# A change to a kernel

A Trainium2 kernel in raw Bass. Each change is traced through the code before it is run; then its result is given, and at the end why.

## The inputs

From the reference program:

~~~python
kernel_name = 'mk_audio_tower_d1_tok_audfeat1024_r4_bd32a4'
~~~

The reference program's inputs, by name, type and shape:

~~~text
x: float32 [16, 375, 256]
L0_tok_W: float32 [512, 256]
L0_tok_b: float32 [256]
L0_ffn_sim_matrix: float32 [256, 8]
L0_ffn_gates: float32 [8]
L0_ffn_q_proj: float32 [8, 256, 128]
L0_ffn_k_proj: float32 [8, 256, 128]
L0_ffn_v_proj: float32 [8, 256, 128]
L0_ffn_o_proj: float32 [8, 128, 256]
~~~

## The kernel

This version passes the check below. Parts that the changes do not touch are left out, as marked.

~~~python
import math
from contextlib import ExitStack
import concourse.bass as bass
from concourse import mybir
P = 128
ALU = mybir.AluOpType
ACT = mybir.ActivationFunctionType
F32 = mybir.dt.float32
F16 = mybir.dt.float16
AX_X = mybir.AxisListType.X
X_SCALE = 2.0 ** 6
LN_SCALE = 2.0 ** 11
W_SCALE = 2.0 ** 8
# ... lines 14 to 16 left out
COS_EPS = 1e-8
NORM_EPS = 1e-12
MASKED = -1e30
def audio_tower_kernel(nc, x, tok_w, tok_b, sim_matrix, gates, q_proj, k_proj, v_proj, o_proj, out):
    B, T1, C = x.shape
    T = T1 - 1
    E, _, D = q_proj.shape
    NT = -(-T // P)
    TP = NT * P
    LAST = T - (NT - 1) * P
    NC = C // P
    PAIRS = NT * E // 2
# ... lines 29 to 32 left out
    SCORE_SCALE = 1.0 / (Q_SCALE * Q_SCALE * math.sqrt(D))
    LOG_P = math.log(P_SCALE)
    with ExitStack() as ctx:
        def sb(name, shape, dt=F32):
            return ctx.enter_context(nc.sbuf_tensor(name, shape, dt))
        def sem(name):
            return ctx.enter_context(nc.semaphore(name))
        h = sb("h", [P, B, NT, C])
        w_qkv = sb("w_qkv", [P, 2, 3, NC, E, D], F16)
        w_o = sb("w_o", [P, 2, E * C], F16)
        w_tok = sb("w_tok", [P, 2, NC, C], F16)
# ... lines 44 to 46 left out
        causal = sb("causal", [P, TP])
        lower = sb("lower", [P, E, E])
        sig = sb("sig", [P, E])
        p_half = sb("p_half", [P, NT])
        m_half = sb("m_half", [P, NT])
        ones = sb("ones", [P, P])
# ... lines 53 to 67 stand in the diff
        xs = [part(region_b, n * NT * C, NT, C) for n in (0, 1)]
        xhl = [sb(f"xhl{n}", [P, 2, NT, C], F16) for n in (1, 2)]
        xT = [sb(f"xT{n}", [P, 2, NC, TP], F16) for n in (1, 2)]
        rnorm_row = sb("rnorm_row", [P, TP])
        inv_norms = part(region_a, 0, NT, TP)
        cosine = part(region_a, NT * TP, NT, T)
        exp1 = part(region_a, 2 * NT * TP, NT, T)
        exp1_hl = sb("exp1_hl", [P, 2, NT, TP], F16)
# ... lines 76 to 78 left out
        hx_scaled = part(region_b, 2 * NT * C, NT, C)
        hx = part(region_b, 3 * NT * C, NT, C)
# ... lines 81 to 88 left out
        xm = sb("xm", [P, E, 2 * NC, TP], F16)
        qT = sb("qT", [P, 2, TP], F16)
        kT = sb("kT", [P, 2, TP], F16)
        vT = sb("vT", [P, 2, TP], F16)
        v_tok = sb("v_tok", [P, 2, NT, D], F16)
        scores = region_a[:, 3 * NT * TP:3 * NT * TP + PW]
        row_max = sb("row_max", [P, NT])
        neg_max = sb("neg_max", [P, NT])
        exp2 = sb("exp2", [P, PW])
        exp2_hl = sb("exp2_hl", [P, 2, PW], F16)
        sum2 = sb("sum2", [P, NT])
        sum2_scaled = sb("sum2_scaled", [P, NT])
        inv_sum2 = sb("inv_sum2", [P, NT])
# ... lines 102 to 107 stand in the diff
        stage_tok = part(region_b, E * C, 2, NC, C)
        stage_sim = sb("stage_sim", [P, 4, NC, E])
        sim_norm = sb("sim_norm", [P, 4, E])
        gate_tmp = sb("gate_tmp", [P, 3, E])
        read_x = sb("read_x", [B, C])
        read_xT = sb("read_xT", [P, NC, B])
        read_bias = sb("read_bias", [B, C])
        read_row = sb("read_row", [B, C])
        d_read = nc.dram_tensor("d_read", [B * C], F32, kind="Internal").ap()
        d_rnorm = nc.dram_tensor("d_rnorm", [B, TP], F32, kind="Internal").ap()
        d_mask = nc.dram_tensor("d_mask", [B, E * TP], F16, kind="Internal").ap()
        bank = [ctx.enter_context(nc.psum_tensor(f"bank{i}", [P, 512], F32)) for i in range(8)]
        qkv_bank = [bank[0], bank[1], bank[5]]
        out_bank = [bank[2], bank[3]]
        work = [bank[4], bank[5]]
        turn = [bank[6], bank[7]]
        def as16(b, n):
            return b[:, 0:n // 2].bitcast(F16)
# ... lines 126 to 155 left out
        s_turned1_lo = sem("turned1_lo")
        s_T1_hi = sem("T1_hi")
        s_T1_lo = sem("T1_lo")
        s_rn_stored = sem("rn_stored")
        s_rn_loaded = sem("rn_loaded")
        s_invn_ready = sem("invn_ready")
        s_dots_done = sem("dots_done")
        s_cos_ready = sem("cos_ready")
        s_exp1_full = sem("exp1_full")
        s_exp1_hi = sem("exp1_hi")
        s_exp1_lo = sem("exp1_lo")
        s_sum1_s = sem("sum1_s")
        s_sum1_i = sem("sum1_i")
        s_att_done = sem("att_done")
# ... lines 170 to 217 left out
        s_ao_hi = sem("ao_hi")
        s_ao_lo = sem("ao_lo")
        s_sum2_s = sem("sum2_s")
        s_sum2_i = sem("sum2_i")
# ... lines 222 to 227 stand in the diff
        s_pool_passed = sem("pool_passed")
        s_dve_passed = sem("dve_passed")
        s_sp_passed = sem("sp_passed")
        LOADS = 2
# ... lines 232 to 251 left out
        def later(b):
            return not isinstance(b, int) or b > 0
        block = ctx.enter_context(nc.Block())
        @block.sync
        def _(sp):
            def load(b, par, waits):
                if waits:
                    sp.wait_ge(s_in_turned, (b - 1) * NC).then_inc(s_sp_passed, 1)
# ... lines 260 to 262 left out
                sp.dma_start(xin[0:LAST, par, NT - 1, :], x[b, 1 + (NT - 1) * P:T1, :]).then_inc(sem_in, 16)
            sp.dma_start(read_x[:, :], x[:, 0, :]).then_inc(s_small_loaded, 16)
            sp.dma_start(stage_tok[:, :, :, :],
                         tok_w.rearrange("(g c p) n -> p g c n", g=2, c=NC)).then_inc(s_tok_loaded, 16)
            sp.wait_ge(s_zeroed, 1).then_inc(s_sp_passed, 1)
            load(0, 0, False)
            load(1, 1, False)
            sp.dma_start(read_bias[:, :], tok_b.partition_broadcast(B)).then_inc(s_small_loaded, 16)
            sp.dma_start(gate_tmp[:, 0, :], gates.partition_broadcast(P)).then_inc(s_small_loaded, 16)
            for c in range(NC):
                sp.dma_start(stage_sim[:, 0, c, :], sim_matrix[c * P:(c + 1) * P, :]).then_inc(s_small_loaded, 16)
            sp.wait_ge(s_setup_dve, 3).then_inc(s_sp_passed, 1)
            sp.dma_start(d_read.rearrange("(b c) -> b c", c=C), read_row[:, :]).then_inc(s_read_stored, 16)
            sp.wait_ge(s_read_stored, 16).then_inc(s_sp_passed, 1)
            sp.dma_start(read_add[:, :, :].rearrange("p b c -> p (b c)"),
                         d_read.partition_broadcast(P)).then_inc(s_read_loaded, 16)
            with sp.Fori(2, B - 1, 2) as i:
# ... lines 280 to 286 stand in the diff
                if g is not None:
                    sp.wait_ge(s_rnorm1, g + 1).then_inc(s_sp_passed, 1)
                    sp.dma_start(d_rnorm[g, :].rearrange("(p t) -> p t", p=P), small[0][:, 5, :]).then_inc(s_rn_stored, 16)
                    sp.wait_ge(s_rn_stored, 16 * (g + 1)).then_inc(s_sp_passed, 1)
                    if later(g):
                        sp.wait_ge(s_invn_ready, NT * g).then_inc(s_sp_passed, 1)
                    sp.dma_start(rnorm_row[:, :], d_rnorm[g, :].partition_broadcast(P)).then_inc(s_rn_loaded, 16)
                if f is not None:
                    sp.wait_ge(s_mask_row, f + 1).then_inc(s_sp_passed, 1)
                    sp.dma_start(d_mask[f, :].rearrange("(e t) -> e t", e=E), maskT[:, :]).then_inc(s_mask_stored, 16)
                    sp.wait_ge(s_mask_stored, 16 * (f + 1)).then_inc(s_sp_passed, 1)
                    if later(f):
                        sp.wait_ge(s_xm_ready, E * f).then_inc(s_sp_passed, 1)
                    sp.dma_start(mask_all[:, :, :].rearrange("p e t -> p (e t)"),
# ... lines 301 to 305 left out
            sp.wait_ge(s_stored, 16 * NT * B).then_inc(s_sp_passed, 1)
        @block.gpsimd
        def _(pool):
            g = nc.gpsimd
            g.memset(ident[:, :], 0.0).then_inc(s_setup_pool, 1)
            pool.wait_ge(s_setup_pool, 1).then_inc(s_pool_passed, 1)
            g.affine_select(out=ident[:, :], in_=ident[:, :], compare_op=ALU.not_equal, fill=1.0, base=0,
                            pattern=[[-1, P]], channel_multiplier=1).then_inc(s_setup_pool, 1)
            pool.wait_ge(s_setup_pool, 2).then_inc(s_pool_passed, 1)
# ... lines 315 to 325 left out
            pool.wait_ge(s_setup_pool, 3).then_inc(s_pool_passed, 1)
# ... lines 327 to 330 left out
            pool.wait_ge(s_setup_dve, 5).then_inc(s_pool_passed, 1)
            g.tensor_tensor(sim_norm[:, 1, :], sim_norm[:, 0, :],
                            p_half[:, 0:1].broadcast_to([P, E]), ALU.pow).then_inc(s_setup_pool, 1)
            def norm_rows(n, b, scale, floor):
                sm, v, chain = small[n], moments[n][:, :, 1], (s_pool1, s_pool2)[n]
                per = 5
                pool.wait_ge((s_moments1, s_moments2)[n], NT * (b + 1)).then_inc(s_pool_passed, 1)
                g.tensor_scalar(sm[:, 0, :], v, LN_EPS, None, ALU.add).then_inc(chain, 1)
                pool.wait_ge(chain, per * b + 1).then_inc(s_pool_passed, 1)
                g.tensor_tensor(sm[:, 1, :], sm[:, 0, :], m_half[:, :], ALU.pow).then_inc(chain, 1)
                pool.wait_ge(chain, per * b + 2).then_inc(s_pool_passed, 1)
                g.tensor_scalar(sm[:, 4, :], sm[:, 1, :], LN_SCALE, None, ALU.mult).then_inc((s_scale1, s_scale2)[n], 1)
                g.tensor_tensor(sm[:, 2, :], v, sm[:, 1, :], ALU.mult).then_inc(chain, 1)
                pool.wait_ge(chain, per * b + 3).then_inc(s_pool_passed, 1)
                g.tensor_tensor(sm[:, 3, :], sm[:, 2, :], sm[:, 1, :], ALU.mult).then_inc(chain, 1)
                pool.wait_ge(chain, per * b + 4).then_inc(s_pool_passed, 1)
                g.tensor_scalar(sm[:, 2, :], sm[:, 3, :], C * scale, floor * scale, ALU.mult, ALU.max).then_inc(chain, 1)
                pool.wait_ge(chain, per * b + 5).then_inc(s_pool_passed, 1)
                if n == 0 and later(b):
                    pool.wait_ge(s_rn_stored, 16 * b).then_inc(s_pool_passed, 1)
                    pool.wait_ge(s_invn_ready, NT * b).then_inc(s_pool_passed, 1)
                g.tensor_tensor(sm[:, 5, :], sm[:, 2, :], m_half[:, :], ALU.pow).then_inc((s_rnorm1, s_rnorm2)[n], 1)
            def low_1(b):
                pool.wait_ge(s_hi1, b + 1).then_inc(s_pool_passed, 1)
                if later(b):
                    pool.wait_ge(s_att_done, NT * b).then_inc(s_pool_passed, 1)
                g.tensor_tensor(xhl[0][:, 1, :, :], xs[0][:, :, :], xhl[0][:, 0, :, :],
                                ALU.subtract).then_inc(s_lo1, 1)
            def route_weights(b):
                at = [0]
                per = 6
                def after(ins):
                    ins.then_inc(s_weigh_pool, 1)
                    at[0] += 1
                    pool.wait_ge(s_weigh_pool, per * b + at[0]).then_inc(s_pool_passed, 1)
                mask = lg[:, 8, :, :]
                pool.wait_ge(s_mask_ready, 2 * (b + 1)).then_inc(s_pool_passed, 1)
                after(g.tensor_tensor(lg[:, 9, :, :], lg[:, 4, :, :], mask, ALU.mult))
                after(g.tensor_scalar(lg[:, 7, :, :], mask, -1.0, 1e9, ALU.add, ALU.mult))
                after(g.tensor_tensor(lg[:, 9, :, :], lg[:, 9, :, :], lg[:, 7, :, :], ALU.add))
                pool.wait_ge(s_weigh_dve, 3 * b + 1).then_inc(s_pool_passed, 1)
                after(g.tensor_tensor(lg[:, 6, :, :], lg[:, 9, :, :],
                                      row3[:, 2, :].unsqueeze(2).broadcast_to([P, NT, E]), ALU.subtract))
                pool.wait_ge(s_weigh_dve, 3 * b + 3).then_inc(s_pool_passed, 1)
                after(g.tensor_tensor(lg[:, 9, :, :], lg[:, 7, :, :],
# ... lines 376 to 381 stand in the diff
                        pool.wait_ge(s_h2_ready, NT * f).then_inc(s_pool_passed, 1)
# ... lines 383 to 392 stand in the diff
                        pool.wait_ge(s_pT_lo_turned, n).then_inc(s_pool_passed, 1)
                    for i in range(NT):
                        sl = slice(S_OFF[i], S_OFF[i] + KEYS[i])
                        last = g.tensor_tensor(exp2_hl[:, 1, sl], exp2[:, sl], exp2_hl[:, 0, sl], ALU.subtract)
                    last.then_inc(s_exp2_lo, 1)
                if f is not None:
                    norm_rows(1, f, LN_SCALE ** 4, NORM_EPS * NORM_EPS)
                if g1 is not None:
# ... lines 401 to 408 stand in the diff
        @block.scalar
        def _(act):
            a = nc.scalar
            for n, w in enumerate((q_proj, k_proj, v_proj)):
# ... lines 413 to 418 left out
            a.activation(w_tok[:, 0, :, :], stage_tok[:, 0, :, :], ACT.Copy, scale=W_SCALE).then_inc(s_wsplit_hi, 1)
            def split_in(b, par):
                for c in range(NC):
# ... lines 422 to 424 left out
                    a.activation(xinT[:, par, 0, c, :], turn[c][:, 0:TP], ACT.Copy, scale=X_SCALE).then_inc(s_in_hi, 1)
            def gelu(b, par):
                act.wait_ge(s_pre_ready, 2 * (b + 1))
                a.activation(h[:, b, 0:NT - 1, :], pre[:, par, 0:NT - 1, :], ACT.Gelu)
                a.activation(h[0:LAST, b, NT - 1, :], pre[0:LAST, par, NT - 1, :], ACT.Gelu).then_inc(s_h_ready, 1)
# ... lines 430 to 437 left out
            for n in range(3):
                a.activation(w_qkv[:, 0, n, :, :, :], stage_qkv[:, n, :, :, :], ACT.Copy,
                             scale=W_SCALE).then_inc(s_wsplit_hi, 1)
            act.wait_ge(s_wo_loaded, 16)
            a.activation(w_o[:, 0, :], stage_o[:, :], ACT.Copy, scale=W_SCALE).then_inc(s_wsplit_hi, 1)
            act.wait_ge(s_setup_dve, 7)
            a.activation(w_sim[:, :, 0, :], stage_sim[:, 3, :, :], ACT.Copy).then_inc(s_wsplit_hi, 1)
            act.wait_ge(s_small_loaded, N_SMALL)
            a.activation(gate_tmp[:, 1, :], gate_tmp[:, 0, :], ACT.Exp, scale=-1.0).then_inc(s_wsplit_hi, 1)
            def high(n, b):
                act.wait_ge((s_xs1, s_xs2)[n], NT * (b + 1))
                if later(b):
                    act.wait_ge((s_att_done, s_turned2_hi)[n], (NT, 1)[n] * b)
                a.activation(xhl[n][:, 0, :, :], xs[n][:, :, :], ACT.Copy).then_inc((s_hi1, s_hi2)[n], 1)
            def head_high(dst, src, done, count, ready, waits, scale):
                act.wait_ge(done, count)
                for q, v in waits:
                    act.wait_ge(q, v)
# ... lines 456 to 467 stand in the diff
                            act.wait_ge(s_exp1_lo, NT * f)
                            act.wait_ge(s_att_done, NT * f)
                            act.wait_ge(s_sum1_s, f)
                        a.activation(exp1[:, t, :], cosine[:, t, :], ACT.Exp, bias=log_p[:, :],
                                     scale=1.0 / (LN_SCALE * LN_SCALE),
                                     accum_out=sum1[:, t:t + 1]).then_inc(s_exp1_full, 1)
                        a.activation(exp1_hl[:, 0, t, 0:T], cosine[:, t, :], ACT.Exp, bias=log_p[:, :],
                                     scale=1.0 / (LN_SCALE * LN_SCALE)).then_inc(s_exp1_hi, 1)
                if n is not None:
                    act.wait_ge(s_scores_out, NT * (n + 1))
                    a.activation(neg_max[:, :], row_max[:, :], ACT.Identity, bias=log_p[:, :],
                                 scale=-SCORE_SCALE).then_inc(s_negmax_ready, 1)
                    act.wait_ge(s_negmax_ready, n + 1)
                    if later(n):
# ... lines 482 to 484 left out
                    for i in range(NT):
                        sl = slice(S_OFF[i], S_OFF[i] + KEYS[i])
                        a.activation(exp2[:, sl], scores[:, sl], ACT.Exp, bias=neg_max[:, i:i + 1],
                                     scale=SCORE_SCALE, accum_out=sum2[:, i:i + 1]).then_inc(s_exp2_full, 1)
                        a.activation(exp2_hl[:, 0, sl], scores[:, sl], ACT.Exp, bias=neg_max[:, i:i + 1],
                                     scale=SCORE_SCALE).then_inc(s_exp2_hi, 1)
                    act.wait_ge(s_pT_hi_turned, n + 1)
                    if later(n):
                        act.wait_ge(s_pv_done, n)
                    a.activation(pT[:, 0, :], as16(turn[1], PW), ACT.Copy).then_inc(s_pT_hi, 1)
                    head_high(aoT, out_bank[1], s_pv_done, n + 1, s_ao_hi,
                              [(s_pair_done, PAIRS * n)] if later(n) else [], 1.0 / (P_SCALE * Q_SCALE))
                if f is not None:
                    high(1, f)
                if m is not None:
                    head_high(qT, qkv_bank[0], s_q_done, m + 1, s_q_hi,
                              [(s_scores_done, NT * m)] if later(m) else [], qkv_out)
                if f is not None:
                    act.wait_ge(s_turned2_hi, f + 1)
                    if later(f):
# ... lines 505 to 522 stand in the diff
            pipeline(act, step)
        @block.vector
        def _(dve):
            v = nc.vector
            v.memset(xin[96:P, :, NT - 1, :], 0.0).then_inc(s_zeroed, 1)
            v.memset(h[96:P, :, NT - 1, :], 0.0).then_inc(s_zeroed, 1)
            dve.wait_ge(s_wsplit_hi, 1)
            v.scalar_tensor_tensor(w_tok[:, 1, :, :].rearrange("p c n -> p (c n)"),
                                   stage_tok[:, 0, :, :].rearrange("p c n -> p (c n)"), W_SCALE,
                                   w_tok[:, 0, :, :].rearrange("p c n -> p (c n)"),
                                   ALU.mult, ALU.subtract).then_inc(s_wsplit_lo, 1)
# ... lines 534 to 536 left out
            v.tensor_tensor(stage_sim[:, 1, :, :], stage_sim[:, 0, :, :], stage_sim[:, 0, :, :],
                            ALU.mult).then_inc(s_setup_dve, 1)
            dve.wait_ge(s_setup_pe, 2)
            v.tensor_tensor(read_row[:, :], bank[2][0:B, 0:C], read_bias[:, :], ALU.add).then_inc(s_setup_dve, 1)
# ... lines 541 to 543 left out
            def split_low(b, par):
                for c in range(NC):
                    dve.wait_ge(s_in_hi, NC * b + c + 1)
                    v.scalar_tensor_tensor(xinT[:, par, 1, c, :], turn[c][:, 0:TP], X_SCALE, xinT[:, par, 0, c, :],
                                           ALU.mult, ALU.subtract).then_inc(s_in_lo, 1)
            def add_read(b, par):
# ... lines 550 to 552 left out
                for lo, n, src in ((0, NT - 1, tok_bank[par][0]), (NT - 1, 1, tok_bank[par][1])):
                    v.scalar_tensor_tensor(
                        pre[:, par, lo:lo + n, :], src[:, 0:n * C].rearrange("p (t c) -> p t c", t=n),
                        1.0 / (X_SCALE * W_SCALE), read_add[:, b, :].unsqueeze(1).broadcast_to([P, n, C]),
                        ALU.mult, ALU.add).then_inc(s_pre_ready, 1)
# ... lines 558 to 566 left out
            v.tensor_scalar(sim_norm[:, 2, :], sim_norm[:, 1, :], NORM_EPS, 1.0 / LN_SCALE, ALU.max,
                            ALU.mult).then_inc(s_setup_dve, 1)
# ... lines 569 to 571 left out
            v.tensor_tensor(stage_sim[:, 3, :, :], stage_sim[:, 0, :, :],
                            sim_norm[:, 3, :].unsqueeze(1).broadcast_to([P, NC, E]), ALU.mult).then_inc(s_setup_dve, 1)
            for n in range(3):
                dve.wait_ge(s_wsplit_hi, n + 2)
                v.scalar_tensor_tensor(w_qkv[:, 1, n, :, :, :].rearrange("p c e d -> p (c e d)"),
                                       stage_qkv[:, n, :, :, :].rearrange("p c e d -> p (c e d)"), W_SCALE,
                                       w_qkv[:, 0, n, :, :, :].rearrange("p c e d -> p (c e d)"),
                                       ALU.mult, ALU.subtract).then_inc(s_wsplit_lo, 1)
            dve.wait_ge(s_wsplit_hi, 5)
            v.scalar_tensor_tensor(w_o[:, 1, :], stage_o[:, :], W_SCALE, w_o[:, 0, :],
                                   ALU.mult, ALU.subtract).then_inc(s_wsplit_lo, 1)
            dve.wait_ge(s_wsplit_hi, 6)
            v.tensor_tensor(w_sim[:, :, 1, :], stage_sim[:, 3, :, :], w_sim[:, :, 0, :],
                            ALU.subtract).then_inc(s_wsplit_lo, 1)
            dve.wait_ge(s_wsplit_hi, 7)
            v.tensor_scalar(gate_tmp[:, 2, :], gate_tmp[:, 1, :], 1.0, None, ALU.add).then_inc(s_setup_dve, 1)
            dve.wait_ge(s_setup_dve, 8)
            v.reciprocal(sig[:, :], gate_tmp[:, 2, :]).then_inc(s_setup_dve, 1)
            def norm_stats(n, b):
# ... lines 591 to 593 left out
                for t in range(NT):
                    dve.wait_ge(st, NT * b + t + 1).then_inc(s_dve_passed, 1)
                    v.bn_aggr(moments[n][:, t, :], stats[n][:, t, :]).then_inc(mo, 1)
            def norm_apply(n, b):
                dve.wait_ge((s_scale1, s_scale2)[n], b + 1)
                if later(b):
                    dve.wait_ge((s_lo1, s_lo2)[n], b)
                if n == 0 and later(b):
                    dve.wait_ge(s_hx_ready, b).then_inc(s_dve_passed, 1)
                for t in range(NT):
                    v.tensor_scalar(xs[n][:, t, :], h[:, b, t, :], moments[n][:, t, 0:1], small[n][:, 4, t:t + 1],
                                    ALU.subtract, ALU.mult).then_inc((s_xs1, s_xs2)[n], 1)
            def head_low(dst, src, hi, count, ready, scale):
                dve.wait_ge(hi, count)
                v.scalar_tensor_tensor(dst[:, 1, 0:T], src[:, 0:T], scale, dst[:, 0, 0:T],
                                       ALU.mult, ALU.subtract).then_inc(ready, 1)
            qkv_out = 1.0 / (LN_SCALE * W_SCALE) * Q_SCALE
# ... lines 611 to 622 stand in the diff
                    ins.then_inc(s_route_dve, 1)
                    at[0] += 1
                    dve.wait_ge(s_route_dve, RP * b + at[0])
                L, M = lg[:, 2, :, :], lg[:, 3, :, :]
                square = [x.rearrange("p t (a b) -> p t a b", a=E) for x in (cmp[:, k, :, :] for k in range(4))]
# ... lines 628 to 630 left out
                v.tensor_copy(logit_parts[:, :, :].rearrange("p t e -> p (t e)"),
                              turn[0][:, 0:NT * 2 * E]).then_inc(s_logits_out, 1)
                dve.wait_ge(s_logits_out, b + 1)
                after(v.tensor_tensor(lg[:, 0, :, :], logit_parts[:, :, 0:E], logit_parts[:, :, E:2 * E], ALU.add))
# ... lines 635 to 657 left out
                v.tensor_tensor(mask16[:, :, :], lg[:, 0, :, :], M, ALU.add).then_inc(s_mask_ready, 1)
                v.tensor_tensor(lg[:, 8, :, :], lg[:, 0, :, :], M, ALU.add).then_inc(s_mask_ready, 1)
                assert at[0] == RP
            def mask_tokens(b, e):
# ... lines 662 to 665 left out
                if later(b):
                    dve.wait_ge(s_v_done, E * (b - 1) + e + 1)
                v.tensor_tensor(xm[:, e, :, 0:T], xT[1][:, :, :, 0:T].rearrange("p a c t -> p (a c) t"),
                                mask_all[:, e, 0:T].unsqueeze(1).broadcast_to([P, 2 * NC, T]),
                                ALU.mult).then_inc(s_xm_ready, 1)
            def step(i, g1, f, m, n):
                def pairs(a, b):
                    if n is not None:
# ... lines 674 to 682 stand in the diff
                        if t == 0 and later(f):
# ... lines 684 to 691 stand in the diff
                            dve.wait_ge(s_negmax_ready, n).then_inc(s_dve_passed, 1)
                        v.tensor_tensor_reduce(scores[:, S_OFF[i]:S_OFF[i] + KEYS[i]], out_bank[i % 2][:, 0:KEYS[i]],
                                               causal[:, TP - P - i * P:TP - P - i * P + KEYS[i]], 1.0, -3e38,
                                               ALU.add, ALU.max, row_max[:, i:i + 1]).then_inc(s_scores_out, 1)
                if g1 is not None:
                    norm_stats(0, g1)
                if n is not None:
                    dve.wait_ge(s_v_turned, n + 1)
                    if later(n):
                        dve.wait_ge(s_pv_done, n)
                    v.tensor_copy(v_tok[:, :, :, :].rearrange("p a t d -> p (a t d)"),
                                  as16(turn[0], 2 * NT * D)).then_inc(s_v_tok_ready, 1)
                if f is not None:
                    dve.wait_ge(s_exp1_full, NT * (f + 1))
                    v.tensor_scalar(sum1_scaled[:, :], sum1[:, :], LN_SCALE, None, ALU.mult).then_inc(s_sum1_s, 1)
                    dve.wait_ge(s_sum1_s, f + 1)
                    v.reciprocal(inv_sum1[:, :], sum1_scaled[:, :]).then_inc(s_sum1_i, 1)
                    dve.wait_ge(s_sum1_i, f + 1).then_inc(s_dve_passed, 1)
                    dve.wait_ge(s_hx_ready, f + 1).then_inc(s_dve_passed, 1)
                    for t in range(NT):
                        dve.wait_ge(s_att_done, NT * f + t + 1)
                        v.scalar_tensor_tensor(h[:, f, t, :], work[(t + 1) % 2][:, 0:C], inv_sum1[:, t:t + 1],
                                               hx[:, t, :], ALU.mult, ALU.add).then_inc(s_h2_ready, 1)
                    dve.wait_ge(s_h2_ready, NT * (f + 1)).then_inc(s_dve_passed, 1)
                    norm_stats(1, f)
                if n is not None:
                    dve.wait_ge(s_pT_lo_turned, n + 1)
                    v.tensor_copy(pT[:, 1, :], as16(turn[0], PW)).then_inc(s_pT_lo, 1)
                if f is not None:
                    norm_apply(1, f)
                if n is not None:
                    head_low(aoT, out_bank[1], s_ao_hi, n + 1, s_ao_lo, 1.0 / (P_SCALE * Q_SCALE))
                    v.tensor_scalar(sum2_scaled[:, :], sum2[:, :], W_SCALE / P_SCALE, None,
                                    ALU.mult).then_inc(s_sum2_s, 1)
                if f is not None:
# ... lines 727 to 729 left out
                    v.tensor_tensor(xhl[1][:, 1, :, :], xs[1][:, :, :], xhl[1][:, 0, :, :],
                                    ALU.subtract).then_inc(s_lo2, 1)
                if n is not None:
# ... lines 733 to 735 left out
                    v.tensor_tensor(out_w[:, :, :], route_w[:, n, :, :],
                                    inv_sum2[:, :].unsqueeze(2).broadcast_to([P, NT, E]),
                                    ALU.mult).then_inc(s_out_w_ready, 1)
                    dve.wait_ge(s_out_w_ready, n + 1)
                if m is not None:
                    head_low(qT, qkv_bank[0], s_q_hi, m + 1, s_q_lo, qkv_out)
                if f is not None:
                    dve.wait_ge(s_turned2_lo, f + 1)
                    v.tensor_copy(xT[1][:, 1, :, :].rearrange("p c t -> p (c t)"),
                                  as16(turn[1], NC * TP)).then_inc(s_T2_lo, 1)
# ... lines 746 to 753 left out
                if f is not None:
                    dve.wait_ge(s_route_exp, f + 1)
                    v.tensor_reduce(row3[:, 3, :], lg[:, 7, :, :], AX_X, ALU.add).then_inc(s_weigh_dve, 1)
                    dve.wait_ge(s_weigh_dve, 3 * f + 2)
                    v.reciprocal(row3[:, 4, :], row3[:, 3, :]).then_inc(s_weigh_dve, 1)
                if g1 is not None:
                    norm_apply(0, g1)
# ... lines 761 to 774 stand in the diff
                        pairs(6 + e, 7 + e)
                    if f is not None:
                        mask_tokens(f, e)
                    if e == E - 2 and m is not None:
# ... lines 779 to 783 left out
        def _(pe):
# ... lines 785 to 862 left out
            def dots(f, t, m=None):
                if t == 1 and m is not None and later(m):
                    pe.wait_ge(s_v_lo, m)
                if t == 0:
                    pe.wait_ge(s_T1_hi, f + 1)
                    pe.wait_ge(s_T1_lo, f + 1)
                    if later(f):
                        pe.wait_ge(s_h2_ready, NT * f)
                if t == 2:
                    pe.wait_ge(s_cos_ready, NT * f + 1)
# ... lines 873 to 876 left out
            def attend(f, t):
                if t == 0:
                    pe.wait_ge(s_exp1_lo, NT * (f + 1))
                    pe.wait_ge(s_cos_ready, NT * (f + 1))
# ... lines 881 to 886 left out
            def logits(f):
                pe.wait_ge(s_T2_hi, f + 1)
                pe.wait_ge(s_T2_lo, f + 1)
                for t in range(NT):
                    dst = turn[0][:, t * 2 * E:(t + 1) * 2 * E]
                    for c in range(NC):
                        t_.matmul(dst, xT[1][:, 0, c, t * P:(t + 1) * P], w_sim[:, c, :, :].rearrange("p a e -> p (a e)"),
                                  start=(c == 0), stop=False, skip_group_check=True)
                    for c in range(NC):
                        last = t_.matmul(dst[:, 0:E], xT[1][:, 1, c, t * P:(t + 1) * P], w_sim[:, c, 0, :],
                                         start=False, stop=(c == NC - 1), skip_group_check=True)
                last.then_inc(s_logits_done, 1)
            def turn_mask(f):
                pe.wait_ge(s_mask_ready, 2 * (f + 1))
                pe.wait_ge(s_T2_lo, f + 1)
                for t in range(NT):
                    last = t_.transpose(as16(turn[1], TP)[0:E, t * P:(t + 1) * P], mask16[:, t, :], ident16[:, :])
                last.then_inc(s_mask_turned, 1)
            def score(n, i):
                if i == 0:
# ... lines 907 to 913 stand in the diff
                              [kT[:, p, 0:KEYS[i]] for p in range(2)], True, True, s_scores_done)
            def turn_v(n):
                pe.wait_ge(s_v_hi, n + 1)
                pe.wait_ge(s_v_lo, n + 1)
                for p in range(2):
                    for t in range(NT):
                        last = t_.transpose(as16(turn[0], 2 * NT * D)[:, (p * NT + t) * D:(p * NT + t + 1) * D],
                                            vT[:, p, t * P:(t + 1) * P], ident16[:, :])
                last.then_inc(s_v_turned, 1)
            def turn_probs(n):
# ... lines 924 to 926 left out
                for p, dst, done in ((0, turn[1], s_pT_hi_turned), (1, turn[0], s_pT_lo_turned)):
                    for i in range(NT):
                        for j in range(i + 1):
                            at = PT_OFF[j] + (i - j) * P
                            last = t_.transpose(as16(dst, PW)[:, at:at + P],
                                                exp2_hl[:, p, S_OFF[i] + j * P:S_OFF[i] + (j + 1) * P], ident16[:, :])
                    last.then_inc(done, 1)
            def probs_v(n):
                pe.wait_ge(s_pT_hi, n + 1)
                pe.wait_ge(s_pT_lo, n + 1)
                for j in range(NT):
                    nq = T - j * P
                    split_product(out_bank[1][:, j * P:T], [v_tok[:, p, j, :] for p in range(2)],
                                  [pT[:, p, PT_OFF[j]:PT_OFF[j] + nq] for p in range(2)], j == 0, j == NT - 1,
                                  s_pv_done if j == NT - 1 else None)
            def pair(n, p):
                t, q = p // (E // 2), p % (E // 2)
                if p == 0:
# ... lines 945 to 953 stand in the diff
                def F(fn, *a):
                    if f is not None:
                        fn(f, *a)
                def M(*us):
                    if m is not None:
                        for u in us:
                            unit(m, u // E, u % E)
# ... lines 961 to 963 left out
                if f is not None:
                    pe.wait_ge(s_hi1, f + 1)
                    if later(f):
# ... lines 967 to 986 left out
                M(4)
                for t in range(NT):
                    F(attend, t)
                M(5)
                N(turn_probs)
                M(6)
                N(probs_v)
                M(7, 8)
                if f is not None:
                    pe.wait_ge(s_hi2, f + 1)
# ... lines 997 to 1009 stand in the diff
                N(pair, 3)
                M(14)
                N(pair, 4)
                M(15)
                N(pair, 5)
                for k in range(6):
                    M(16 + k)
                    N(pair, 6 + k)
                M(22, 23)
# ... lines 1019 to 1023 left out
def kernel(**inputs):
# ... lines 1025 to 1034 left out
    B, T1, C = inputs['x'].shape
# ... lines 1036 to 1040 left out
~~~

## The check

Each version is built for the chip and then run in the instruction-level simulator with its race detector on. The run must end, and the outputs must be finite and agree with the reference within bounds. A version can fail by a data race, a semaphore race, a deadlock, NaN or inf, wrong values, a read of memory that it has not written, or a refusal by the build. The simulator fills memory that was never written with NaN and refuses most reads of bytes that still belong to an earlier tile.

## Change 1, to the kernel above

~~~diff
--- before.py
+++ after.py
@@ -53,15 +53,16 @@
         log_p = sb("log_p", [P, 1])
         region_a = sb("region_a", [P, max(B * C, 3 * NT * TP + PW)])
         region_b = sb("region_b", [P, 4 * NT * C])
+        region_c = sb("region_c", [P, 4 * NT * C])
         def part(region, start, *dims):
             flat = region[:, start:start + math.prod(dims)]
             names = "abcd"[:len(dims)]
             sizes = {k: n for k, n in zip(names[1:], dims[1:])}
             return flat.rearrange(f"p ({' '.join(names)}) -> p {' '.join(names)}", **sizes)
         read_add = part(region_a, 0, B, C)
-        xin = sb("xin", [P, 2, NT, C])
+        xin = part(region_c, 0, 2, NT, C)
         xinT = sb("xinT", [P, 2, 2, NC, TP], F16)
-        pre = sb("pre", [P, 2, NT, C])
+        pre = part(region_c, 2 * NT * C, 2, NT, C)
         stats = [sb(f"stats{n}", [P, NT, 6]) for n in (1, 2)]
         moments = [sb(f"moments{n}", [P, NT, 2]) for n in (1, 2)]
         small = [sb(f"small{n}", [P, 6, NT]) for n in (1, 2)]
@@ -102,6 +103,8 @@
         pT = sb("pT", [P, 2, PW], F16)
         aoT = sb("aoT", [P, 2, TP], F16)
         out_w = sb("out_w", [P, NT, E])
+        prod = part(region_c, 0, 2, E // 2, C)
+        prod_sum = part(region_c, E * C, 3, C)
         stage = xm[:, :, :, :].rearrange("p e m t -> p (e m t)")[:, 0:2 * (3 * NC * E * D)].bitcast(F32)
         stage_qkv = stage.rearrange("p (m c e d) -> p m c e d", m=3, c=NC, e=E)
         stage_o = region_b[:, 0:E * C]
@@ -222,6 +225,9 @@
         s_out_w_ready = sem("out_w_ready")
         s_pair_done = sem("pair_done")
         s_pair_added = sem("pair_added")
+        s_pair_scaled = sem("pair_scaled")
+        s_tile_summed = sem("tile_summed")
+        s_tile_ready = sem("tile_ready")
         s_pool1 = sem("pool1")
         s_pool2 = sem("pool2")
         s_stored = sem("stored")
@@ -280,7 +286,7 @@
                 load(i, 0, True)
                 load(i + 1, 1, True)
             def store(n, t):
-                sp.wait_ge(s_pair_added, n * NT * E + (t + 1) * E).then_inc(s_sp_passed, 1)
+                sp.wait_ge(s_tile_ready, n * NT + t + 1).then_inc(s_sp_passed, 1)
                 rows = P if t < NT - 1 else LAST
                 sp.dma_start(out[n, t * P:t * P + rows, :], h[0:rows, n, t, :]).then_inc(s_stored, 16)
             def step(i, g, f, m, n):
@@ -376,6 +382,16 @@
                                       row3[:, 4, :].unsqueeze(2).broadcast_to([P, NT, E]), ALU.mult))
                 after(g.tensor_tensor(route_w[:, b, :, :], lg[:, 9, :, :], mask, ALU.mult))
                 assert at[0] == per
+            def add_tile(n, t):
+                buf, per = t % 2, 2 * NT
+                pool.wait_ge(s_pair_scaled, PAIRS * n + (t + 1) * (E // 2)).then_inc(s_pool_passed, 1)
+                g.tensor_tensor(prod_sum[:, 0:2, :], prod[:, buf, 0:2, :], prod[:, buf, 2:4, :],
+                                ALU.add).then_inc(s_tile_summed, 1)
+                pool.wait_ge(s_tile_summed, per * n + 2 * t + 1).then_inc(s_pool_passed, 1)
+                g.tensor_tensor(prod_sum[:, 2, :], prod_sum[:, 0, :], prod_sum[:, 1, :], ALU.add).then_inc(s_tile_summed, 1)
+                pool.wait_ge(s_tile_summed, per * n + 2 * t + 2).then_inc(s_pool_passed, 1)
+                pool.wait_ge(s_pair_added, PAIRS * n + (t + 1) * (E // 2)).then_inc(s_pool_passed, 1)
+                g.tensor_tensor(h[:, n, t, :], prod_sum[:, 2, :], h[:, n, t, :], ALU.add).then_inc(s_tile_ready, 1)
             def step(i, g1, f, m, n):
                 if f is not None:
                     if later(f):
@@ -383,10 +399,6 @@
                     g.tensor_scalar(hx_scaled[:, :, :], xs[0][:, :, :], 1.0 / LN_SCALE, None, ALU.mult).then_inc(s_hx_s, 1)
                     pool.wait_ge(s_hx_s, f + 1).then_inc(s_pool_passed, 1)
                     g.tensor_tensor(hx[:, :, :], hx_scaled[:, :, :], h[:, f, :, :], ALU.add).then_inc(s_hx_ready, 1)
-                    for t in range(NT):
-                        pool.wait_ge(s_exp1_hi, NT * f + t + 1).then_inc(s_pool_passed, 1)
-                        g.tensor_tensor(exp1_hl[:, 1, t, 0:T], exp1[:, t, :], exp1_hl[:, 0, t, 0:T],
-                                        ALU.subtract).then_inc(s_exp1_lo, 1)
                 if n is not None:
                     pool.wait_ge(s_exp2_hi, NT * (n + 1)).then_inc(s_pool_passed, 1)
                     if later(n):
@@ -401,8 +413,20 @@
                     norm_rows(0, g1, 1.0, 1e-38)
                 if f is not None:
                     route_weights(f)
+                if n is not None:
+                    add_tile(n, 0)
                 if g1 is not None:
                     low_1(g1)
+                    pool.wait_ge(s_rn_loaded, 16 * (g1 + 1)).then_inc(s_pool_passed, 1)
+                    if later(g1):
+                        pool.wait_ge(s_cos_ready, NT * g1).then_inc(s_pool_passed, 1)
+                    for t in range(NT):
+                        g.tensor_scalar(inv_norms[:, t, :].rearrange("p (a b) -> p a b", a=NT),
+                                        rnorm_row[:, :].rearrange("p (b a) -> p a b", a=NT), small[0][:, 5, t:t + 1],
+                                        1.0 / COS_EPS, ALU.mult, ALU.min).then_inc(s_invn_ready, 1)
+                if n is not None:
+                    for t in range(1, NT):
+                        add_tile(n, t)
             pool.wait_ge(s_h_ready, B).then_inc(s_pool_passed, 1)
             pool.wait_ge(s_setup_dve, 9).then_inc(s_pool_passed, 1)
             pipeline(pool, step)
@@ -456,12 +480,27 @@
                 a.activation(dst[:, 0, 0:T], src[:, 0:T], ACT.Copy, scale=scale).then_inc(ready, 1)
             qkv_out = 1.0 / (LN_SCALE * W_SCALE) * Q_SCALE
             def step(i, g1, f, m, n):
+                def scale_pairs(lo, hi):
+                    for p in range(lo, hi) if n is not None else ():
+                        t, q = p // (E // 2), p % (E // 2)
+                        act.wait_ge(s_pair_done, PAIRS * n + p + 1)
+                        if p == 0:
+                            act.wait_ge(s_out_w_ready, n + 1)
+                        if q == 0 and t == 2:
+                            act.wait_ge(s_tile_summed, 2 * NT * n + 1)
+                        elif q == 0 and later(n):
+                            act.wait_ge(s_tile_summed, 2 * NT * n - (1 if t == 0 else 3))
+                        a.activation(prod[:, t % 2, q, :], out_bank[p % 2][:, C:2 * C], ACT.Copy,
+                                     scale=out_w[:, t, 2 * q + 1:2 * q + 2]).then_inc(s_pair_scaled, 1)
                 if f is not None:
                     act.wait_ge(s_turned1_hi, f + 1)
                     if later(f):
                         act.wait_ge(s_dots_done, NT * f)
                     a.activation(xT[0][:, 0, :, :].rearrange("p c t -> p (c t)"), as16(turn[0], NC * TP),
                                  ACT.Copy).then_inc(s_T1_hi, 1)
+                    act.wait_ge(s_turned1_lo, f + 1)
+                    a.activation(xT[0][:, 1, :, :].rearrange("p c t -> p (c t)"), as16(turn[1], NC * TP),
+                                 ACT.Copy).then_inc(s_T1_lo, 1)
                     for t in range(NT):
                         act.wait_ge(s_cos_ready, NT * f + t + 1)
                         if t == 0 and later(f):
@@ -505,18 +544,25 @@
                         act.wait_ge(s_xm_ready, E * f)
                     a.activation(xT[1][:, 0, :, :].rearrange("p c t -> p (c t)"), as16(turn[0], NC * TP),
                                  ACT.Copy).then_inc(s_T2_hi, 1)
+                scale_pairs(0, 2)
                 if f is not None:
                     act.wait_ge(s_mask_turned, f + 1)
                     if later(f):
                         act.wait_ge(s_mask_stored, 16 * f)
                     a.activation(maskT[:, :], as16(turn[1], TP)[0:E, :], ACT.Copy).then_inc(s_mask_row, 1)
+                scale_pairs(2, 3)
+                if f is not None:
                     act.wait_ge(s_weigh_pool, 6 * f + 4)
                     a.activation(lg[:, 7, :, :], lg[:, 6, :, :], ACT.Exp).then_inc(s_route_exp, 1)
+                scale_pairs(3, 4)
                 if g1 is not None:
                     high(0, g1)
+                scale_pairs(4, 5)
                 if m is not None:
                     head_high(kT, qkv_bank[1], s_k_done, m + 1, s_k_hi,
                               [(s_scores_done, NT * m)] if later(m) else [], qkv_out)
+                scale_pairs(5, PAIRS)
+                if m is not None:
                     head_high(vT, qkv_bank[2], s_v_done, E * (m + 1), s_v_hi,
                               [(s_v_turned, m)] if later(m) else [], qkv_out)
             act.wait_ge(s_consts, 2)
@@ -611,12 +657,10 @@
             def add_pair(n, p):
                 t, e0 = p // (E // 2), 2 * (p % (E // 2))
                 dve.wait_ge(s_pair_done, PAIRS * n + p + 1)
-                for k in range(2):
-                    if k or e0:
-                        dve.wait_ge(s_pair_added, NT * E * n + 2 * p + k)
-                    v.scalar_tensor_tensor(h[:, n, t, :], out_bank[p % 2][:, k * C:(k + 1) * C],
-                                           out_w[:, t, e0 + k:e0 + k + 1], h[:, n, t, :],
-                                           ALU.mult, ALU.add).then_inc(s_pair_added, 1)
+                if e0:
+                    dve.wait_ge(s_pair_added, PAIRS * n + p)
+                v.scalar_tensor_tensor(h[:, n, t, :], out_bank[p % 2][:, 0:C], out_w[:, t, e0:e0 + 1], h[:, n, t, :],
+                                       ALU.mult, ALU.add).then_inc(s_pair_added, 1)
             def route(b):
                 at = [0]
                 def after(ins):
@@ -674,9 +718,6 @@
                         for p in range(a, b):
                             add_pair(n, p)
                 if f is not None:
-                    dve.wait_ge(s_turned1_lo, f + 1)
-                    v.tensor_copy(xT[0][:, 1, :, :].rearrange("p c t -> p (c t)"),
-                                  as16(turn[1], NC * TP)).then_inc(s_T1_lo, 1)
                     for t in range(NT):
                         dve.wait_ge(s_invn_ready, NT * f + t + 1)
                         dve.wait_ge(s_dots_done, NT * f + t + 1)
@@ -684,8 +725,22 @@
                             dve.wait_ge(s_exp1_hi, NT * f)
                         v.tensor_tensor(cosine[:, t, :], work[t % 2][:, 0:T], inv_norms[:, t, 0:T],
                                         ALU.mult).then_inc(s_cos_ready, 1)
-                if n is not None:
+                def exp_low(t):
+                    if f is not None:
+                        dve.wait_ge(s_exp1_hi, NT * f + t + 1)
+                        if t == 0 and later(f):
+                            dve.wait_ge(s_att_done, NT * f)
+                        v.tensor_tensor(exp1_hl[:, 1, t, 0:T], exp1[:, t, :], exp1_hl[:, 0, t, 0:T],
+                                        ALU.subtract).then_inc(s_exp1_lo, 1)
+                exp_low(0)
+                if n is None:
+                    exp_low(1)
+                    exp_low(2)
+                else:
                     for i in range(NT):
+                        if i == NT - 1:
+                            exp_low(1)
+                            exp_low(2)
                         dve.wait_ge(s_scores_done, NT * n + i + 1).then_inc(s_dve_passed, 1)
                         if i == 0 and later(n):
                             dve.wait_ge(s_exp2_hi, NT * n).then_inc(s_dve_passed, 1)
@@ -761,14 +816,6 @@
                 pairs(4, 5)
                 if m is not None:
                     head_low(kT, qkv_bank[1], s_k_hi, m + 1, s_k_lo, qkv_out)
-                if g1 is not None:
-                    dve.wait_ge(s_rn_loaded, 16 * (g1 + 1)).then_inc(s_dve_passed, 1)
-                    if later(g1):
-                        dve.wait_ge(s_cos_ready, NT * g1).then_inc(s_dve_passed, 1)
-                    for t in range(NT):
-                        v.tensor_scalar(inv_norms[:, t, :].rearrange("p (a b) -> p a b", a=NT),
-                                        rnorm_row[:, :].rearrange("p (b a) -> p a b", a=NT), small[0][:, 5, t:t + 1],
-                                        1.0 / COS_EPS, ALU.mult, ALU.min).then_inc(s_invn_ready, 1)
                 pairs(5, 6)
                 for e in range(E):
                     if e < 6:
@@ -907,7 +954,8 @@
                     pe.wait_ge(s_q_lo, n + 1)
                     pe.wait_ge(s_k_lo, n + 1)
                     if later(n):
-                        pe.wait_ge(s_pair_added, NT * E * n)
+                        pe.wait_ge(s_pair_added, PAIRS * n)
+                        pe.wait_ge(s_pair_scaled, PAIRS * n)
                 if i == 2:
                     pe.wait_ge(s_scores_out, NT * n + 1)
                 split_product(out_bank[i % 2][:, 0:KEYS[i]], [qT[:, p, i * P:(i + 1) * P] for p in range(2)],
@@ -945,9 +993,8 @@
                     pe.wait_ge(s_ao_hi, n + 1)
                     pe.wait_ge(s_ao_lo, n + 1)
                 if p >= 2:
-                    pe.wait_ge(s_pair_added, NT * E * n + 2 * (p - 1))
-                elif later(n):
-                    pe.wait_ge(s_pair_added, NT * E * n - 2 * (1 - p))
+                    pe.wait_ge(s_pair_added, PAIRS * n + p - 1)
+                    pe.wait_ge(s_pair_scaled, PAIRS * n + p - 1)
                 split_product(out_bank[p % 2][:, :], [aoT[:, k, t * P:(t + 1) * P] for k in range(2)],
                               [w_o[:, k, 2 * q * C:(2 * q + 2) * C] for k in range(2)], True, True, s_pair_done)
             def step(i, g1, f, m, n):
@@ -997,13 +1044,15 @@
                     if n is not None:
                         pe.wait_ge(s_pT_lo, n + 1)
                     turn_rows(1, f, 0, turn[0], s_turned2_hi)
+                M(9)
+                if f is not None:
                     pe.wait_ge(s_lo2, f + 1)
                     turn_rows(1, f, 1, turn[1], s_turned2_lo)
                 N(pair, 0)
-                M(9)
+                M(10)
                 F(logits)
                 N(pair, 1)
-                M(10, 11, 12)
+                M(11, 12)
                 N(pair, 2)
                 F(turn_mask)
                 M(13)
~~~

### Trace

1. Hunks in order.
- `region_c` [P, 4*NT*C] replaces `xin` and `pre`, which become views of it.
- `prod` and `prod_sum` are also views of `region_c`.
- New semaphores: `s_pair_scaled`, `s_tile_summed`, `s_tile_ready`.
- SP `store` waits on `s_tile_ready`.
- Pool: `add_tile` is new, the `exp1_hl` low half leaves, and `inv_norms` arrives.
- ACT: `scale_pairs` on `out_bank[p % 2][:, C:2 * C]`, and the `xT[0]` low copy from `turn[1]`.
- DVE: `add_pair` keeps only columns 0:C, `exp_low` arrives, and the `xT[0]` copy and `inv_norms` leave.
- PE: `score` and `pair` waits are rescaled, and units 9 and 10 move.

2. Sizes. `pair` fills a 512-column bank with 2C columns, so C=256 and NC=2. Pairs run 0..11 and units 0..23, so E=8, NT=3, PAIRS=12. `region_c` holds 3072 floats: `xin` 0..1535, `pre` 1536..3071, `prod` 2*4*256 = 0..2047, `prod_sum` 2048..2815. It all fits. SBUF use is unchanged, since the two old tensors were 1536 floats each.

3. Can `prod` overwrite live `xin` or `pre`? ACT writes `prod` only after `s_pair_done`, late in the pipeline. The gelus precede `act.wait_ge(s_consts, 2)` and the pipeline in ACT order as far as printed. The PE turns of `xin` feed `s_in_turned`, then `pre`, then `s_h_ready`. Pool waits `s_h_ready, B` before its pipeline. The overlay closes there.

4. `inv_norms` moves to Pool, and `region_a` starts with `read_add`, which DVE reads. Could Pool overwrite it early? `pool.wait_ge(s_h_ready, B)` follows the last gelu, which follows every `s_pre_ready`, hence every read of `read_add`. For later batches, `s_cos_ready, NT * g1` covers DVE's reads of the previous `inv_norms`. `small[0][:, 5, ...]` was written by Pool, but `s_rn_loaded` descends from `s_rnorm1`, so the read is fenced. Both operands are in SBUF, which Pool may access.

5. `prod` slots. Tile t uses buffer t%2, and Pool increments `s_tile_summed` six times per n: 1,2 for tile 0, 3,4 for tile 1, 5,6 for tile 2. The first of each pair is the reader of `prod`.
- n=0: p=8 (t=2, q=0) waits for 1, the read of buffer 0 by tile 0.
- n=1: p=0 waits for 6-1=5, tile 2's read of buffer 0; p=4 waits for 6-3=3, tile 1's read of buffer 1; p=8 waits for 7.
- Last n: the same formula.
All three are the right readers.

6. `prod_sum` and `h`. Op 2 waits for op 1 (`2 * t + 1`) and op 3 waits for op 2. Op 3 of tile 1 reads slice 2, which tile 2's op 2 rewrites after a wait on tile 2's op 1. Op 3 reads `h` after `s_pair_added` reaches 12n+4(t+1), all four DVE adds of the tile. SP stores after `s_tile_ready` reaches 3n+t+1, the final add.

7. `out_w` now has a second reader, ACT. Can DVE rewrite it for n+1 too soon? DVE's `head_low(aoT, ...)` waits `s_ao_hi` n+1 before the write. ACT issues that after the previous step's `scale_pairs(5, PAIRS)`, and ACT completes in order. Covered.

8. `exp_low` on DVE. It waits `s_exp1_hi` 3f+t+1, and at t=0 `s_att_done, NT * f`, the reads by `attend`. The wait for `s_exp1_hi` follows the full exponential on ACT. DVE issues all three cosines first, so ACT can reach every exponential. `exp_low(1)` and `exp_low(2)` stand before score 2, and ACT does all exponentials before waiting for the scores. No cycle.

9. `xT[0]` low copy on ACT: its overwrite sits behind `s_dots_done, NT * f` just above, and `dots` waits `s_T1_lo`. It reads `turn[1]` after `s_turned1_lo`. Ordered.

10. Could the interleaving deadlock? ACT `scale_pairs(0, 2)` follows `s_T2_hi`. PE does `turn_rows`, pair 0, `logits` (needing T2_hi and T2_lo), pair 1, so ACT's two waits are met. Pair 2 needs added and scaled 1; `turn_mask` then lets ACT reach pair 2. Pair 3 needs scaled 2. Route weights op 4 on Pool precedes its wait for DVE, so ACT passes `6 * f + 4`. Pair 5 needs scaled 4; `kT` needs unit 15, issued before pair 5. ACT's p=8 needs Pool's `add_tile(n, 0)`, which needs scaled and added 4. Pool's `low_1` needs `high(0, g1)`, issued by ACT before pair 4. SP's `s_tile_ready` wait is fed by Pool at the end of the step. The DVE calls in lines 746 to 753 are left out, so where pairs 0 to 3 sit there cannot be read. The printed waits close no cycle.

11. The removed PE wait for p=0,1 at a later n: `score` at i=0 now waits `s_pair_added` and `s_pair_scaled` at 12n, so the banks are free. Pair 0 also waits for `s_ao_hi` and `s_ao_lo`, behind the score reads. For p>=2, counts 12n+p-1 mean that pair p-2 was consumed by both engines. The PE side is covered.

12. What orders the two consumers of one pair? Pair 2 writes `out_bank[0][:, :]`, bank 2, all 128 partitions. DVE: `dve.wait_ge(s_pair_done, PAIRS * n + p + 1)`, reading `out_bank[p % 2][:, 0:C]`. ACT: `act.wait_ge(s_pair_done, PAIRS * n + p + 1)`, reading `out_bank[p % 2][:, C:2 * C]`. Both are released by one increment. ACT's remaining waits are `s_out_w_ready` and `s_tile_summed`; DVE's is its own `s_pair_added`. Neither waits for the other's read of pair p. The columns are disjoint, but the bank and all four quadrants are shared. The Trainium skill's PSUM page says that two engines in one bank and quadrant at once collide, a ScalarE read against a VectorE read included, at disjoint columns too, and that the readers get wrong data. The old `add_pair` took both halves on DVE alone. The printed two-engine readers of one bank (`head_high` then `head_low`, `split_in` then `split_low`) are chained by a semaphore. This pair is not.

13. Does any schedule line separate them by accident? In the last stretch ACT runs `scale_pairs(5, PAIRS)` while DVE runs `pairs(6 + e, 7 + e)`; for p=6 and up both can sit waiting for the same `s_pair_done`. Nothing printed keeps them apart.

14. Operand legality: `ACT.Copy` with a [P,1] SBUF `scale` is an ACTIVATE pointer operand, which the Trainium skill allows on its ScalarE page. The `prod` output is F32 in SBUF.

15. Weighing. Counts, overlays, buffer reuse and queue order all hold as printed. What remains is the unordered ACT and DVE access to `bank[2]` and `bank[3]`. Both are reads, so a detector that compares only bytes written would let it through, which leaves real doubt. By the bank rule it is a conflict met at the first pairs of n=0. The forecast is a PSUM bank conflict.

Verdict before the run: it fails with a data race (chance of passing: 45 in 100).

### Result

The version failed with a data race.

~~~text
PsumBankConflict: PSUM bank conflict (core 0): Activation READ(bank2) and the earlier DVE READ(bank2) both use PSUM bank 2, partitions 0-31, and nothing orders them: the earlier instruction is DVE instruction #252 and engine Activation is only synchronized with DVE instructions through #249.
Prior Instruction I-1846 : DVE TensorScalarPtr wait:S[pair_done]>=1 out=[dt.float32@h_set:[[12288, 128], [1, 256]]] in=[dt.float32@bank2_set:[[512, 128], [1, 256]], dt.float32@out_w_set:[[24, 128], [1, 1]], dt.float32@h_set:[[12288, 128], [1, 256]]] op0=AluOpType.mult reverse0=False op1=AluOpType.add reverse1=False apply_transpose=False is_tensor_scalar_addr=False is_scalar_tensor_tensor=True is_tensor_tensor_scan=False negate_second_output=False  update:S[pair_added]++1
Current Instruction I-1026 : ACT Activation wait:S[out_w_ready]>=1 out=[dt.float32@region_c_set:[[3072, 128], [1, 256]]] in=[dt.float32@bank2_set+256:[[512, 128], [1, 256]], 0, dt.float32@out_w_set+1:[[24, 128], [1, 1]], 0] func=ActivationFunctionType.Copy  update:S[pair_scaled]++1
~~~

## Trying a fix

Step 12 found this fault. `s_pair_done` at 1 releases both bank 2 readers: DVE's `s_pair_added` read at columns 0 to 255, and Activation's `s_pair_scaled` read at 256. DVE #252 lies beyond Activation's known #249. ACT must wait for that pair's `s_pair_added`; one line orders all twelve pairs.

~~~diff
--- before.py
+++ after.py
@@ -485,4 +485,5 @@
                         t, q = p // (E // 2), p % (E // 2)
                         act.wait_ge(s_pair_done, PAIRS * n + p + 1)
+                        act.wait_ge(s_pair_added, PAIRS * n + p + 1)
                         if p == 0:
                             act.wait_ge(s_out_w_ready, n + 1)
~~~

DVE adds once per pair, so count 12n+p+1 is exactly the add of pair p. PE waits for both consumers before refilling a bank, so the opposite order is closed too. The new risk is a cycle: ACT now waits for DVE. Pairs 4 to 11 stand before the matching DVE waits for ACT; pairs 0 to 3 likely stand before the `s_route_exp` wait, in left-out lines. A second hidden fault remains possible, but a pass is likelier. Chance of passing: 80 in 100.

The patched version passed the check.

The patched version passed, so `s_pair_added` orders the two reads and the new wait closes no cycle; it was not run on a chip. The patch cures the fault and keeps the split of the work. It gives up the overlap of both engines on one pair, while different pairs may still overlap. The forecast guessed at the left-out place of DVE's pairs 0 to 3; the pass shows only that the order ends.

## Why change 1 failed

The rule is the PSUM bank rule of the Trainium skill's PSUM page: two engines may not use one bank and quadrant at once, reads against reads included. Before the change `add_pair` read both halves on DVE alone, so PE's waits for `s_pair_added` were enough.

A run on a chip can be harmed: the page measured a ScalarE read against a VectorE read at disjoint columns of a bank, with the error raised and wrong data when they overlap. Not run on a chip here.

The trace in hindsight. Step 12 decided it. Step 15's "met at the first pairs of n=0" agrees with the message, and its doubt about a byte-only detector is settled: read against read is reported.

Step 10 holds two statements that are wrong as worded. "Route weights op 4 on Pool precedes its wait for DVE": op 4 stands after `pool.wait_ge(s_weigh_dve, 3 * b + 1)`; only the wait for `3 * b + 3` comes later. "ACT's p=8 needs Pool's `add_tile(n, 0)`, which needs scaled and added 4": ACT waits for `s_tile_summed` 6n+1, which the first add of that tile gives after `s_pair_scaled` 12n+4; that tile's wait for `s_pair_added` comes only before its third add. Its "fed by Pool at the end of the step" is true of tiles 1 and 2 only: `add_tile(n, 0)` stands before `low_1`. None of the three makes a cycle.

Step 7's count is one short as worded: the rewrite of `out_w` for n+1 stands behind `s_ao_hi` n+2, and `s_ao_hi` n+1 would precede ACT's reads for n. Its conclusion holds.

Step 10 also rested on left-out DVE lines; the patched version ran to the end with that order.

To carry over. When a change splits the evacuation of one PSUM bank between ScalarE and VectorE on the same quadrant, check that one engine's read is ordered after the other's, since disjoint columns and a shared producer semaphore do not separate them.
